# A change to a kernel

A Trainium2 kernel in raw Bass. Each change is traced through the code before it is run; then its result is given, and at the end why.

## The reference

~~~python
import numpy as np
import jax
import jax.numpy as jnp
def _softmax(x, axis=-1):
    return jax.nn.softmax(x, axis=axis)
def _gelu(x):
    return jax.nn.gelu(x, approximate=True)
def _silu(x):
    return jax.nn.silu(x)
def _sigmoid(x):
    return jax.nn.sigmoid(x)
def _layernorm(x, axis=-1, eps=1e-05):
    m = jnp.mean(x, axis=axis, keepdims=True)
    v = jnp.var(x, axis=axis, keepdims=True)
    return (x - m) / jnp.sqrt(v + eps)
def _scatter_add(tgt, idx, src, axis=0):
    return tgt.at[idx].add(src)
def _segment_sum(src, seg, n):
    return jax.ops.segment_sum(src, seg, n)
kernel_name = 'mk_gnn_ffn_d1_gnn_r8_331f6f'
def setup_inputs(seed: int=0):
    np.random.seed(seed)
    _w = jnp.asarray
    def _rec_inputs():
        import jax
        import jax.numpy as jnp
        _gk = jax.random.key(seed)
        x = -8.776e-05 + 1 * jax.random.normal(jax.random.fold_in(_gk, 1), (1250, 512), jnp.float32)
        _s = jax.random.randint(jax.random.fold_in(_gk, 2), (10000,), 0, 1250, jnp.int32)
        _d = jax.random.randint(jax.random.fold_in(_gk, 3), (10000,), 0, 1250, jnp.int32)
        _loop = jnp.arange(1250, dtype=jnp.int32)
        src = jnp.concatenate([_s, _d, _loop])
        dst = jnp.concatenate([_d, _s, _loop])
        _o = jnp.argsort(dst, stable=True)
        src = src[_o]
        dst = dst[_o]
        return (x, src, dst)
    x, src, dst = _rec_inputs()
    def _L0_gnn_setup():
        import jax, jax.numpy as jnp
        import numpy as np
        N = 1250
        D = 512
        H = 4 * D
        E = 20000
        K = 8
        DELTA = D // K
        def _gcn_conv(x, W, b, src, dst, norm, n):
            msgs = x[src] * norm[:, None]
            agg = jax.ops.segment_sum(msgs, dst, num_segments=n)
            return agg @ W + b
        key = jax.random.key(seed)
        k0, k1, k2, k3, k4, k5 = jax.random.split(key, 6)
        x_all = jax.random.normal(k0, (N, D), dtype=jnp.float32)
        edge_index = jax.random.randint(k1, (2, E), 0, N, dtype=jnp.int64)
        s1 = 1.0 / np.sqrt(D)
        s2 = 1.0 / np.sqrt(H)
        W1 = jax.random.uniform(k2, (D, H), jnp.float32, -s1, s1)
        b1 = jnp.zeros((H,), jnp.float32)
        W2 = jax.random.uniform(k3, (H, D), jnp.float32, -s2, s2)
        b2 = jnp.zeros((D,), jnp.float32)
        return {'x_all': x_all, 'max_iter': 10, 'ix': 0, 'edge_index': edge_index, 'aug_loss': 0, 'W1': W1, 'b1': b1, 'W2': W2, 'b2': b2}
    _L0_gnn_all = _L0_gnn_setup()
    _L0_gnn_in = {k: v for k, v in _L0_gnn_all.items() if k in ('W1', 'b1', 'W2', 'b2')}
    del _L0_gnn_all
    def _L0_ffn_setup():
        import jax, jax.numpy as jnp
        import numpy as np
        B, S, D = (8, 512, 512)
        E, K, M = (16, 2, 1024)
        key = jax.random.key(seed)
        ks = jax.random.split(key, 5)
        return {'x': jax.random.normal(ks[0], (B, S, D), dtype=jnp.float32), 'wg': jax.random.normal(ks[1], (D, E), dtype=jnp.float32) * D ** (-0.5), 'w0': jax.random.normal(ks[2], (E, D, M), dtype=jnp.float32) * D ** (-0.5), 'w1': jax.random.normal(ks[3], (E, D, M), dtype=jnp.float32) * D ** (-0.5), 'wo': jax.random.normal(ks[4], (E, M, D), dtype=jnp.float32) * M ** (-0.5)}
    _L0_ffn_all = _L0_ffn_setup()
    _L0_ffn_in = {k: v for k, v in _L0_ffn_all.items() if k in ('wg', 'w0', 'w1', 'wo')}
    del _L0_ffn_all
    return {'x': x, 'src': src, 'dst': dst, 'L0_gnn_W1': _L0_gnn_in['W1'], 'L0_gnn_b1': _L0_gnn_in['b1'], 'L0_gnn_W2': _L0_gnn_in['W2'], 'L0_gnn_b2': _L0_gnn_in['b2'], 'L0_ffn_wg': _L0_ffn_in['wg'], 'L0_ffn_w0': _L0_ffn_in['w0'], 'L0_ffn_w1': _L0_ffn_in['w1'], 'L0_ffn_wo': _L0_ffn_in['wo']}
def reference(x, src, dst, L0_gnn_W1, L0_gnn_b1, L0_gnn_W2, L0_gnn_b2, L0_ffn_wg, L0_ffn_w0, L0_ffn_w1, L0_ffn_wo):
    import jax
    import jax.numpy as jnp
    def _L0_gnn_ref(x_all, max_iter, ix, edge_index, aug_loss, W1, b1, W2, b2):
        import jax, jax.numpy as jnp
        import numpy as np
        N = 1250
        D = 512
        H = 4 * D
        E = 20000
        K = 8
        DELTA = D // K
        def _gcn_conv(x, W, b, src, dst, norm, n):
            msgs = x[src] * norm[:, None]
            agg = jax.ops.segment_sum(msgs, dst, num_segments=n)
            return agg @ W + b
        n = x_all.shape[0]
        loop = jnp.arange(n, dtype=edge_index.dtype)
        src = jnp.concatenate([edge_index[0], loop])
        dst = jnp.concatenate([edge_index[1], loop])
        deg = jax.ops.segment_sum(jnp.ones_like(src, dtype=x_all.dtype), dst, num_segments=n)
        dinv = jnp.where(deg > 0, jax.lax.rsqrt(deg), 0.0)
        norm = dinv[src] * dinv[dst]
        x = _gcn_conv(x_all, W1, b1, src, dst, norm, n)
        z = jax.nn.relu(x)
        z = _gcn_conv(z, W2, b2, src, dst, norm, n)
        zk = z.reshape(n, K, DELTA)
        nrm = jnp.sqrt(jnp.sum(zk * zk, axis=2, keepdims=True))
        zk = zk / jnp.maximum(nrm, 1e-12)
        return zk.reshape(n, D)
    def _L0_ffn_ref(x, wg, w0, w1, wo):
        import jax, jax.numpy as jnp
        import numpy as np
        B, S, D = (8, 512, 512)
        E, K, M = (16, 2, 1024)
        gate_logits = jnp.einsum('bsd,de->bse', x, wg)
        top_vals, top_idx = jax.lax.top_k(gate_logits, K)
        top_w = jax.nn.softmax(top_vals.astype(jnp.float32), axis=-1).astype(x.dtype)
        dense_w = jnp.sum(jax.nn.one_hot(top_idx, E, dtype=x.dtype) * top_w[..., None], axis=-2)
        out = jnp.zeros_like(x)
        for e in range(E):
            h = jax.nn.silu(x @ w0[e]) * (x @ w1[e])
            out = out + dense_w[..., e:e + 1] * (h @ wo[e])
        return out
    edge_index = jnp.stack([src, dst])
    x = x + _L0_gnn_ref(_layernorm(x, axis=-1), 10, 0, edge_index, 0, L0_gnn_W1, L0_gnn_b1, L0_gnn_W2, L0_gnn_b2)
    x = x + _L0_ffn_ref(_layernorm(x, axis=-1)[None], L0_ffn_wg, L0_ffn_w0, L0_ffn_w1, L0_ffn_wo)[0]
    return x
_drawn_inputs = setup_inputs
def setup_inputs(seed=0):
    import zlib
    import numpy as np
    out = dict(_drawn_inputs(seed))
    spreads = {'L0_gnn_b1': (0.0, 0.1), 'L0_gnn_b2': (0.0, 0.1)}
    factors = {}
    for name, (base, spread) in spreads.items():
        noise = np.random.default_rng([zlib.crc32(name.encode()), seed]).standard_normal(out[name].shape)
        drawn = base * np.exp(spread * noise) if base else spread * noise
        out[name] = jnp.asarray(drawn.astype(out[name].dtype))
    for name, factor in factors.items():
        out[name] = (out[name] * factor).astype(out[name].dtype)
    return out
~~~

## The kernel

This version passes the check below. Parts that the changes do not touch are left out, as marked.

~~~python
from contextlib import ExitStack
import concourse.bass as bass
from concourse import mybir
F32 = mybir.dt.float32
F32R = mybir.dt.float32r
F16 = mybir.dt.float16
BF16 = mybir.dt.bfloat16
I32 = mybir.dt.int32
ALU = mybir.AluOpType
ACT = mybir.ActivationFunctionType
AX_X = mybir.AxisListType.X
P = 128
GROUP = 64
LN_EPS = 1e-5
NORM_EPS = 1e-12
SLOTS = 224
SB = SLOTS - P
NO_NODE = 1300
Y_RING = 3
def gnn_moe_kernel(nc, x, src, dst, W1, b1, W2, b2, wg, w0, w1, wo, out):
    N, D = x.shape
    H = W1.shape[1]
    NE = src.shape[0]
    X, _, M = w0.shape
    NT = -(-N // P)
    NP = NT * P
    LAST = N - (NT - 1) * P
    KT, HT, MT = D // P, H // P, M // P
    G = D // GROUP
    ET = -(-NE // P)
# ... lines 31 to 33 left out
    U = 4
    EC = ET + 2 * U
    BMAX = (2 * N + X * SLOTS) // SLOTS
    NIDX = BMAX + 1
    BPE = -(-N // SLOTS)
    NCH = [(0, 512), (512, 512), (1024, NP - 1024)]
    CCH = [(0, 512), (512, 512), (1024, N - 1024)]
    ZC = 256
# ... lines 42 to 51 stand in the diff
            return ctx.enter_context(nc.sbuf_tensor(name, shape, dt))
        def sem(name):
            return ctx.enter_context(nc.semaphore(name))
        ARENA = 192512
        arena = ctx.enter_context(nc.sbuf_tensor("arena", [P, ARENA], mybir.dt.uint8))
        arena_base = nc.sbuf_base - ARENA
        def at(name, offset, shape, dt=F32):
            return nc.alloc_sbuf_tensor_at(name, shape, dt, offset=arena_base + offset)
        CT = at("CT", 0, [P, NT, NP])
        CTr = at("CTr", 0, [P, NT, NP], F32R)
        erow = at("erow", 0, [P, 4, P], I32)
# ... lines 63 to 97 left out
        xt = at("xt", 51200, [P, NT, D])
        zn = at("zn", 71680, [P, 2, D])
        sq = at("sq", 75776, [P, 2, D])
        x_re = at("x_re", 79872, [P, 2, D])
        xn2 = at("xn2", 83968, [P, 2, D])
        xnT = at("xnT", 88064, [P, D])
# ... lines 104 to 109 stand in the diff
        raw = at("raw", 146432, [P, 3, KT * 512])
        xT_r = at("xT_r", 171008, [P, KT, SLOTS], F32R)
        hT_r = at("hT_r", 174592, [P, MT, SLOTS], F32R)
        hT_l = at("hT_l", 181760, [P, MT, SLOTS], F32R)
        hT_b = at("hT_b", 188928, [P, MT, SLOTS], BF16)
        sil = at("sil", 92160, [P, 2, SLOTS])
        h_f = at("h_f", 93952, [P, 2, SLOTS])
        grow = at("grow", 95744, [P, 2, D])
        ysb = at("ysb", 99840, [P, 2, D])
        xT_b = at("xT_b", 83968, [P, KT, SLOTS], BF16)
        xT_l = at("xT_l", 85760, [P, KT, SLOTS], BF16)
# ... lines 121 to 129 left out
        ones = sb("ones", [P, P])
        upper = sb("upper", [P, P])
# ... lines 132 to 134 left out
        span_c = sb("span_c", [P, 4])
        run_table = sb("run_table", [1, 3, 16], I32)
        mv = sb("mv", [P, NT, 2])
# ... lines 138 to 140 left out
        crowded = sb("crowded", [1, 2], I32)
        small = sb("small", [P, 12, NT])
        dinv = sb("dinv", [P, NT])
        scl = sb("scl", [P, NT])
        b1c = sb("b1c", [P, HT])
# ... lines 146 to 163 stand in the diff
        idx_now = sb("idx_now", [P, 2], I32)
        ps = ctx.enter_context(nc.psum_tensor("ps", [P, 8, 512], F32))
        consts = sem("consts")
        zero_set = sem("zero_set")
        y_zeroed = sem("y_zeroed")
# ... lines 169 to 176 left out
        span_ready = sem("span_ready")
# ... lines 178 to 186 left out
        rsqrt_in, rsqrt_out = sem("rsqrt_in"), sem("rsqrt_out")
# ... lines 188 to 212 left out
        y_split = sem("y_split")
# ... lines 214 to 219 left out
        gate_ps = sem("gate_ps")
        st_xn = [sem("st_xn0"), sem("st_xn1")]
        exp_in = sem("exp_in")
        exp_out = sem("exp_out")
        routes = sem("routes")
# ... lines 225 to 233 stand in the diff
        xT_done = sem("xT_done")
        ld_raw = [sem(f"ld_raw{i}") for i in range(3)]
        prep_act, prep_dve, prep_pool = sem("prep_act"), sem("prep_dve"), sem("prep_pool")
        xT_round = sem("xT_round")
        wo_used = sem("wo_used")
# ... lines 239 to 256 left out
        FIRST = [W0A, W1A, W0B, W1B]
        EACH = [WOA, WOB, W0A, W1A, W0B, W1B]
        RAW_SLOTS = 3
# ... lines 260 to 263 left out
        FREE = [
            lambda b: lambda e: e.wait_ge(wo_used, b + 1),
            lambda b: lambda e: e.wait_ge(yb_ps, b + 1),
            lambda b: lambda e: e.wait_ge(gu_ps, b * MT + MT // 2),
            lambda b: lambda e: e.wait_ge(gu_ps, b * MT + MT // 2),
# ... lines 269 to 275 stand in the diff
                    engine.value_load(run_table[0:1, 2, bass.ds(t, 1)], min_val=0, max_val=(NT - 1) * -(-ET // U)))
        def edge_column(first, i, j):
            return nc.s_assert_within(first + i * U + j, 0, EC - 2, skip_runtime_bounds_check_because="the last group ends at EC or before")
        block = ctx.enter_context(nc.Block())
        @block.sync
        def _(sp):
# ... lines 282 to 291 left out
            sp.dma_start(x_in[0:LAST, NT - 1, :], x[(NT - 1) * P:N, :]).then_inc(ld_x, 16)
            sp.dma_start(b1c[:, :], b1.rearrange("(h p) -> p h", p=P), allow_slow_non_contiguous=True).then_inc(ld_small, 16)
            sp.dma_start(b2b[:, :], b2.rearrange("(a d) -> a d", a=1).broadcast_to([P, D])).then_inc(ld_small, 16)
            sp.dma_start(wgs[:, :, :], wg.rearrange("(k p) e -> p k e", p=P)).then_inc(ld_small, 16)
            sp.wait_ge(zero_set, 1)
            sp.dma_start(y_rows[X * SLOTS:BMAX * SLOTS, :].rearrange("(p j) d -> p j d", p=SLOTS // 2),
                         zero_row[0:SLOTS // 2, :].unsqueeze(1).broadcast_to([SLOTS // 2, 2 * (BMAX - X), D])).then_inc(y_zeroed, 16)
            def load_group(g):
                sp.dma_start(raw1[:, :, :], W1[:, bass.ds(g * (HQ * P), HQ * P)].rearrange("(k p) h -> p k h", p=P)).then_inc(ld_w1, 16)
                sp.dma_start(raw2[:, :, :], W2[bass.ds(g * (HQ * P), HQ * P), :].rearrange("(h p) d -> p h d", p=P)).then_inc(ld_w2, 16)
# ... lines 302 to 310 left out
            sp.wait_ge(y_split, NT)
# ... lines 312 to 329 left out
            with sp.Fori(0, n_blocks) as b:
                own = sp.value_load(block_expert[0:1, bass.ds(b, 1)], min_val=0, max_val=X - 1)
                nxt = sp.value_load(block_expert[0:1, bass.ds(b + 1, 1)], min_val=0, max_val=X - 1)
                for i, piece in enumerate(EACH):
                    slot = (len(FIRST) + i) % RAW_SLOTS
                    before = (FIRST + EACH)[:len(FIRST) + i - RAW_SLOTS + 1]
                    if before[-1] in BY_DVE:
                        sp.wait_ge(prep_dve, b * count(EACH, BY_DVE) + count(before, BY_DVE))
                    if before[-1] in BY_POOL:
                        sp.wait_ge(prep_pool, b * count(EACH, BY_POOL) + count(before, BY_POOL) + 1)
                    sp.dma_start(raw[:, slot, :].rearrange("p (k m) -> p k m", m=512),
                                 piece[2](own if i < 2 else nxt)).then_inc(ld_raw[slot], 16)
            for t in range(NT):
                sp.wait_ge(comb, t + 1)
                n = P if t < NT - 1 else LAST
                sp.dma_start(out[t * P:t * P + n, :], xt[0:n, t, :]).then_inc(st_out, 16)
            sp.wait_ge(st_out, 16 * NT)
        @block.gpsimd
        def _(pool):
            g = nc.gpsimd
            g.memset(erow[:, :, :], NO_NODE).then_inc(edge_pad, 1)
            g.iota(iota_n[:, :], pattern=[[1, NP]], base=0, channel_multiplier=0,
                   allow_small_or_imprecise_dtypes=True).then_inc(consts, 1)
            g.memset(ident[:, :], 0.0).then_inc(consts, 1)
            g.memset(ones[:, :], 1.0).then_inc(consts, 1)
            g.memset(upper[:, :], 1.0).then_inc(consts, 1)
            g.memset(valid[:, :], 1.0).then_inc(consts, 1)
            g.memset(loops[:, :], 0.0).then_inc(consts, 1)
            g.memset(minus_half[:, :], -0.5).then_inc(consts, 1)
            pool.wait_ge(consts, 7)
            g.affine_select(out=ident[:, :], in_=ident[:, :], compare_op=ALU.not_equal, fill=1.0, base=0,
                            pattern=[[-1, P]], channel_multiplier=1).then_inc(consts, 1)
            g.affine_select(out=upper[:, :], in_=upper[:, :], compare_op=ALU.is_ge, fill=0.0, base=-1,
                            pattern=[[1, P]], channel_multiplier=-1).then_inc(consts, 1)
            g.affine_select(out=valid[:, :], in_=valid[:, :], compare_op=ALU.is_ge, fill=0.0, base=N - 1,
                            pattern=[[-P, NT]], channel_multiplier=-1).then_inc(consts, 1)
            pool.wait_ge(consts, 10)
            g.tensor_copy(ident_h, ident[:, :]).then_inc(consts, 1)
            g.memset(ecol[:, :, ET:EC], NO_NODE).then_inc(consts, 1)
            for q in range(2):
                g.iota(tlo[:, q, :], pattern=[[P, NT]], base=q * (P - 1), channel_multiplier=0,
# ... lines 371 to 408 stand in the diff
            n_blocks = pool.value_load(block_expert[0:1, 33:34], min_val=2, max_val=BMAX)
            def fetch(b):
                pool.wait_ge(g_trans, b + 1)
                g.tensor_copy(idx_now[:, 0:1], idx_all[:, 0, bass.ds(b, 1)]).then_inc(idx_ready, 1)
                g.tensor_copy(idx_now[0:SB, 1:2], idx_all[0:SB, 1, bass.ds(b, 1)]).then_inc(idx_ready, 1)
                pool.wait_ge(idx_ready, b * 2 + 2)
                hold(0)
                g.indirect_dma_start(out=grow[:, 0, :], out_offset=None, in_=xn_rows,
                                     in_offset=bass.IndirectOffsetOnAxis(ap=idx_now[:, 0:1], axis=0)).then_inc(gath_a, 16)
                g.indirect_dma_start(out=grow[0:SB, 1, :], out_offset=None, in_=xn_rows,
                                     in_offset=bass.IndirectOffsetOnAxis(ap=idx_now[0:SB, 1:2], axis=0)).then_inc(gath_b, 16)
            def rest(piece, stream, b):
                m, half, _ = piece
                pool.wait_ge(prep_act, b * len(EACH) + stream + 1)
                g.tensor_tensor(w_l[:, m, half, :], raw[:, stream % RAW_SLOTS, :],
                                w_r[:, m, half, :].bitcast(F32), ALU.subtract).then_inc(prep_pool, 1)
            fetch(0)
            rest(W1B, 3, 0)
            with pool.Fori(0, n_blocks) as b:
                fetch(b + 1)
# ... lines 429 to 434 stand in the diff
            for t in range(NT):
                n = P if t < NT - 1 else LAST
                if t >= Y_RING:
                    pool.wait_ge(comb, t - Y_RING + 1)
                for k in range(2):
                    g.indirect_dma_start(out=ygath[0:n, t % Y_RING, k, :], out_offset=None, in_=y_rows,
                                         in_offset=bass.IndirectOffsetOnAxis(ap=sloti[0:n, k, t:t + 1], axis=0)
                                         ).then_inc(ygat[t % Y_RING], 16)
        @block.scalar
        def _(act):
            s = nc.scalar
            def c_tile(t, par):
# ... lines 447 to 449 left out
                s.activation(crow[:, par, 0:N], ps[:, 3 * par:3 * par + 3, :].rearrange("p a n -> p (a n)")[:, 0:N],
                             ACT.Copy, accum_out=deg[:, bass.ds(t, 1)]).then_inc(c_row, 1)
# ... lines 452 to 560 left out
            with act.Fori(0, n_blocks) as b:
# ... lines 562 to 574 left out
                act.dma_start(y_rows[bass.ds(b * SLOTS, P), :], ysb[:, 0, :]).then_inc(st_ya, 16)
                act.dma_start(y_rows[bass.ds(b * SLOTS + P, SB), :], ysb[0:SB, 1, :]).then_inc(st_yb, 16)
        @block.vector
        def _(v):
            V = nc.vector
            steps = [0]
            def then(ins):
                steps[0] += 1
                ins.then_inc(dve, 1)
                v.wait_ge(dve, steps[0])
# ... lines 585 to 599 left out
            v.wait_ge(consts, CONSTS)
            for q in range(2):
                V.tensor_scalar(rel[:, q, :], tlo[:, 1, :], spans[:, 0, q:q + 1], None, ALU.is_ge)
                then(V.tensor_scalar(rel[:, 2 + q, :], tlo[:, 0, :], spans[:, 1, q:q + 1], None, ALU.is_le))
            V.tensor_tensor(rel[:, 0:2, :], rel[:, 0:2, :], rel[:, 2:4, :], ALU.mult).then_inc(rel_ready, 1)
# ... lines 605 to 607 left out
            v.wait_ge(rel_t, 1)
            for q in range(2):
                then(V.tensor_tensor(jval[0:NT, q, 0:ET], ps[0:NT, 1, 0:ET], jidx[0:NT, q, 0:ET], ALU.mult))
                then(V.tensor_reduce(span_c[0:NT, q:q + 1], jval[0:NT, q, 0:ET], AX_X, ALU.max))
            then(V.tensor_scalar(span_c[0:NT, 1:2], span_c[0:NT, 1:2], -1.0, 256.0, ALU.mult, ALU.add))
# ... lines 613 to 620 stand in the diff
            then(V.tensor_copy(dst_h[:, :], ecol[:, 1, :]))
            with v.Fori(0, NT) as t:
                first, groups, base = read_run(v, t)
                with v.Fori(0, groups) as i:
                    g = base + i
                    for j in range(0, U, 2):
                        v.wait_ge(oh_free, g * 2 + (j // 2 + 1))
                        V.tensor_tensor(oh_dst[:, bass.ds(g % 2 * (U * P) + j * P, 2 * P)].rearrange("p (j n) -> p j n", j=2),
                                        iota_n[:, bass.ds(t * P, P)].unsqueeze(1).broadcast_to([P, 2, P]),
                                        dst_h[:, bass.ds(edge_column(first, i, j), 2)].unsqueeze(2).broadcast_to([P, 2, P]),
                                        ALU.is_equal)
                        for k in (j, j + 1):
                            last = V.tensor_scalar(oh_src[:, bass.ds(g % 2 * (U * NP) + k * NP, N)], iota_n[:, 0:N],
                                                   ecol[:, 0, bass.ds(edge_column(first, i, k), 1)], None, ALU.is_equal)
                        last.then_inc(oh_ready, 1)
            v.wait_ge(ln_squared, NT)
            V.tensor_scalar(small[:, 1, :], ln_sq[:, :], 1.0 / D, LN_EPS, ALU.mult, ALU.add).then_inc(rsqrt_in, 1)
            v.wait_ge(c_row, NT + 2)
            V.tensor_reduce(most[:, 0:1], deg[:, :], AX_X, ALU.max).then_inc(crowd_in, 1)
            V.tensor_scalar(small[:, 2, :], deg[:, :], 1.0, None, ALU.max).then_inc(rsqrt_in, 1)
            v.wait_ge(rsqrt_out, 2)
            for t in range(NT):
                V.tensor_scalar(diag[:, t * P:(t + 1) * P], ident[:, :], dinv[:, t:t + 1], None,
                                ALU.mult).then_inc(diag_ready, 1)
            V.tensor_tensor(scl[:, :], dinv[:, :], small[:, 0, :], ALU.mult).then_inc(scl_ready, 1)
# ... lines 646 to 649 left out
            def make_xs(t):
                if t >= 3:
                    v.wait_ge(xs_ready, t - 2)
                V.tensor_scalar(xs_f[:, t % 3, :], x_in[:, t, :], ln_neg[:, t:t + 1], scl[:, t:t + 1], ALU.add,
                                ALU.mult).then_inc(xs_made, 1)
            def split_xs(t):
                v.wait_ge(xs_round, t + 1)
                V.tensor_tensor(xs_l[:, t, :], xs_f[:, t % 3, :], xs_r[:, t, :].bitcast(F32), ALU.subtract).then_inc(xs_ready, 1)
# ... lines 658 to 687 left out
            for lo, w in NCH:
                for m in range(KT):
                    v.wait_ge(agg_ps, n + 1)
                    V.tensor_tensor(agg_f[:, n % 2, 0:w], ps[:, n % 8, 0:w], dinv_row[:, lo:lo + w],
                                    ALU.mult).then_inc(agg_scaled, 1)
# ... lines 693 to 695 left out
                    V.tensor_tensor(agg_l[:, m, lo:lo + w], agg_f[:, n % 2, 0:w], agg_r[:, m, lo:lo + w].bitcast(F32),
                                    ALU.subtract).then_inc(agg_done, 1)
                    n += 1
            def hidden(g, c):
                for h in range(HQ):
# ... lines 701 to 704 left out
                    V.tensor_tensor(z_l[:, c % 2, h, :], z_f[:, h, :], z_r[:, c % 2, h, :].bitcast(F32),
                                    ALU.subtract).then_inc(z_done, 1)
            def add_up(g, c):
                for t in (2 * c, 2 * c + 1):
                    v.wait_ge(y_ps, g * NT + (t + 2))
                    V.tensor_tensor(yacc[:, t, :], ps[:, 4 + t % 4, :], yacc[:, t, :], ALU.add).then_inc(y_done, 1)
                    if isinstance(g, int):
                        v.wait_ge(y_round, t + 1)
                        V.scalar_tensor_tensor(y_l[:, t, :], yacc[:, t, :], dinv[:, t:t + 1], y_r[:, t, :].bitcast(F32),
                                               ALU.mult, ALU.subtract).then_inc(y_split, 1)
# ... lines 715 to 726 left out
                add_up(HG - 1, c - 1)
            add_up(HG - 1, NZ - 1)
            v.wait_ge(ld_small, 48)
            def take_z(t):
                v.wait_ge(o_ps, t + 1)
# ... lines 732 to 761 stand in the diff
            c3 = c16[:, :].rearrange("p (t e) -> p t e", e=X)
            over = lambda ap: ap.unsqueeze(2).broadcast_to([P, NT, X])
            then(V.tensor_copy(gate[:, 0, :], ps[:, 5, 0:LW]))
            for k in range(2):
                then(V.tensor_reduce(tops[:, k, :], g3(k), AX_X, ALU.max))
                then(V.tensor_tensor(g3(2), g3(k), over(tops[:, k, :]), ALU.is_equal))
                then(V.tensor_tensor(g3(3), g3(2), c3, ALU.mult))
                then(V.tensor_reduce(tops[:, 7, :], g3(3), AX_X, ALU.max))
                then(V.tensor_tensor(g3(4 + k), c3, over(tops[:, 7, :]), ALU.is_equal))
                if k == 0:
# ... lines 772 to 807 stand in the diff
            then(V.tensor_reduce(bef[0:1, 0:32], bt, AX_X, ALU.add))
            then(V.tensor_scalar(bef[0:1, 0:32], bef[0:1, 0:32], float(X - 1), None, ALU.min))
# ... lines 810 to 815 stand in the diff
                m, half, _ = piece
                lo, hi = (0, KT * 512) if part is None else (part * KT * 256, (part + 1) * KT * 256)
                if part in (None, 0):
                    v.wait_ge(ld_raw[stream % RAW_SLOTS], (b * (len(EACH) // RAW_SLOTS) + stream // RAW_SLOTS + 1) * 16)
                    free(v)
                ins = V.tensor_copy(w_b[:, m, half, lo:hi], raw[:, stream % RAW_SLOTS, lo:hi])
                if piece not in BY_POOL:
                    if part in (None, 1):
                        v.wait_ge(prep_act, b * len(EACH) + stream + 1)
                    if part is None:
                        ins = V.tensor_tensor(w_l[:, m, half, :], raw[:, stream % RAW_SLOTS, :],
                                              w_r[:, m, half, :].bitcast(F32), ALU.subtract)
# ... lines 828 to 832 left out
            def take_xT(b):
# ... lines 834 to 837 left out
                V.tensor_tensor(xT_l[:, :, P:SLOTS], ps[:, 1, 0:KT * SB].rearrange("p (k n) -> p k n", k=KT),
                                xT_r[:, :, P:SLOTS].bitcast(F32), ALU.subtract).then_inc(xT_done, 1)
# ... lines 840 to 842 left out
            with v.Fori(0, n_blocks) as b:
                for m in range(MT):
                    v.wait_ge(silu_done, b * MT + m + 1)
                    V.tensor_tensor(h_f[:, m % 2, :], ps[:, 4 + m % 2, 0:SLOTS], sil[:, m % 2, :], ALU.mult).then_inc(h_done, 1)
# ... lines 847 to 851 left out
                    V.tensor_tensor(hT_l[:, m, :], h_f[:, m % 2, :], hT_r[:, m, :].bitcast(F32), ALU.subtract).then_inc(h_split, 1)
# ... lines 853 to 866 left out
        def _(pe):
            T = nc.tensor
            pe.wait_ge(consts, CONSTS)
            pe.wait_ge(edge_rows, 1)
            for q in range(4):
                last = T.transpose(ps[:, 0, q * P:(q + 1) * P], erowf[:, q, :], ident[:, :])
# ... lines 873 to 877 left out
            for j, (c, rhs) in enumerate(((1, ident), (2, ident), (2, upper))):
                last = T.matmul(ps[0:1, 1, 16 * j:16 * j + NT], span_c[0:NT, c:c + 1], rhs[0:NT, 0:NT],
# ... lines 880 to 882 left out
            def count_edges(par, g, start):
                for j in range(U):
                    if j % 2 == 0:
                        pe.wait_ge(oh_ready, g * 2 + (j // 2 + 1))
                    for q, (lo, w) in enumerate(CCH):
                        last = T.matmul(ps[:, 3 * par + q, 0:w], oh_dst[:, bass.ds(g % 2 * (U * P) + j * P, P)],
# ... lines 889 to 892 left out
            def run_of(t):
                groups = pe.value_load(run_table[0:1, 1, bass.ds(t, 1)], min_val=2, max_val=-(-ET // U))
# ... lines 895 to 906 left out
            def turn(t, par):
                pe.wait_ge(c_row, t + 3)
                for q, n in enumerate((4, 4, 2)):
                    pe.wait_ge(ct_done, t * 3 + max(q, 1))
                    for a in range(n):
                        k = 4 * q + a
                        last = T.transpose(ps[:, 6 + q % 2, a * P:(a + 1) * P], crow[:, par, k * P:(k + 1) * P], ident[:, :])
# ... lines 914 to 927 left out
            for q, (lo, w) in enumerate(NCH):
                last = T.matmul(ps[:, 4 + q, 0:w], ones[:, :], diag[:, lo:lo + w], start=True, stop=True)
# ... lines 930 to 932 left out
            def aggregate_in(parts, counts, as_type):
                for q, (lo, w) in enumerate(NCH):
# ... lines 935 to 938 left out
                    for k in range(NT):
# ... lines 940 to 943 left out
                        for m in range(KT):
                            for part in parts:
                                last = T.matmul(ps[:, (q * KT + m) % 8, 0:w], as_type(part[:, k, m * P:(m + 1) * P]), counts[:, k, lo:lo + w],
# ... lines 947 to 953 left out
            def layer_1(g, c):
                nodes = slice(c * ZC, (c + 1) * ZC)
                for h in range(HQ):
                    cols = slice(h * P, (h + 1) * P)
                    for k in range(KT):
                        for w, a in ((W1_r, agg_r), (W1_b, agg_l), (W1_l, agg_b)):
                            last = T.matmul(ps[:, (c * HQ + h) % 4, 0:ZC], w[:, k, cols], a[:, k, nodes],
                                            start=k == 0 and w is W1_r, stop=k == KT - 1 and w is W1_l)
                    last.then_inc(z_ps, 1)
            def layer_2(g, c):
                pe.wait_ge(z_done, g * (NZ * HQ) + ((c + 1) * HQ + 2))
                for a in range(2):
                    t = 2 * c + a
                    pe.wait_ge(y_done, g * NT + max(t - 3, 0) + 1)
                    for h in range(HQ):
                        for z, w in ((z_r, W2_r), (z_l, W2_r), (z_b, W2_l)):
                            last = T.matmul(ps[:, 4 + t % 4, :], z[:, c % 2, h, a * P:(a + 1) * P], w[:, h, :],
                                            start=h == 0 and z is z_r, stop=h == HQ - 1 and z is z_b)
                    last.then_inc(y_ps, 1)
# ... lines 973 to 984 left out
            def gate_tile(t):
                pe.wait_ge(xn_done, t + 1)
                for k in range(KT):
                    last = T.transpose(ps[:, 3 + t % 2, k * P:(k + 1) * P], xn2[:, t % 2, k * P:(k + 1) * P], ident[:, :])
                last.then_inc(xnT_ps, 1)
                pe.wait_ge(xnT_done, t + 1)
                for k in range(KT):
# ... lines 992 to 1004 stand in the diff
                    last.then_inc(o_ps, 1)
                    if t >= 2:
                        gate_tile(t - 2)
            with pe.If(is_crowded == 0):
                aggregate_out((y_r, y_l), CTr, lambda part: part)
            with pe.Else():
                aggregate_out((y_r, y_l), CT, lambda part: part.bitcast(F32))
# ... lines 1012 to 1019 stand in the diff
                for k in range(KT):
                    T.transpose(ps[:, 0, k * P:(k + 1) * P], grow[:, 0, k * P:(k + 1) * P], ident[:, :])
                for k in range(KT):
                    last = T.transpose(ps[:, 1, k * SB:(k + 1) * SB], grow[0:SB, 1, k * P:(k + 1) * P], ident[0:SB, 0:SB])
                last.then_inc(g_trans, 1)
# ... lines 1025 to 1027 left out
            with pe.Fori(0, n_blocks) as b:
                pe.wait_ge(xT_done, b + 1)
                for m in range(MT):
# ... lines 1031 to 1037 left out
                    for mat, bank in ((0, 2), (1, 4)):
                        for k in range(KT):
                            cols = slice(k * HM + col, k * HM + col + P)
                            for w, a in ((w_r, xT_r), (w_b, xT_l), (w_l, xT_b)):
                                last = T.matmul(ps[:, bank + m % 2, 0:SLOTS], w[:, mat, half, cols], a[:, k, :],
                                                start=k == 0 and w is w_r, stop=k == KT - 1 and w is w_l)
                    last.then_inc(gu_ps, 1)
                turn_rows(b + 1)
                pe.wait_ge(yb_done, b * 2 + 2)
                for m in range(MT):
# ... lines 1048 to 1053 left out
                    for bank, lo, n in ((6, 0, P), (7, P, SB)):
                        for h, w in ((hT_r, w_r), (hT_l, w_r), (hT_b, w_l)):
                            last = T.matmul(ps[0:n, bank, :], h[:, m, lo:lo + n], w[:, 2, half, j * D:(j + 1) * D],
# ... lines 1057 to 1076 left out
~~~

## The check

Each version is built for the chip and then run in the instruction-level simulator with its race detector on. The run must end, and the outputs must be finite and agree with the reference within bounds. A version can fail by a data race, a semaphore race, a deadlock, NaN or inf, wrong values, a read of memory that it has not written, or a refusal by the build. The simulator fills memory that was never written with NaN and refuses most reads of bytes that still belong to an earlier tile.

## Change 1, to the kernel above

~~~diff
--- before.py
+++ after.py
@@ -42,10 +42,10 @@
     NZ = NP // ZC
     HQ = 2
     HG = HT // HQ
+    ROUND = 1.5 * 2 ** 23
     COUNT_MAX = 4095
     assert NT == 10 and KT == 4 and MT == 8 and 0 < EB <= P and NE > 3 * P
     xn_rows = nc.dram_tensor("xn_rows", [N, D], F32).ap()
-    slot_token = nc.dram_tensor("slot_token", [NIDX * SLOTS, 1], I32).ap()
     y_rows = nc.dram_tensor("y_rows", [BMAX * SLOTS, D], F32).ap()
     with ExitStack() as ctx:
         def sb(name, shape, dt=F32):
@@ -104,6 +104,9 @@
         LW = NT * X
         gate = at("gate", 71680, [P, 12, LW])
         btab = at("btab", 79360, [1, 32, X])
+        etab = at("etab", 81408, [P, X, X])
+        oh_place = at("oh_place", 90112, [P, 2 * NT, SLOTS], F16)
+        oh_block = at("oh_block", 99072, [P, 2 * NT, 32], F16)
         w_r = at("w_r", 0, [P, 3, 2, KT * 512], F32R)
         w_l = at("w_l", 105472, [P, 3, 2, KT * 512], BF16)
         w_b = at("w_b", 130048, [P, 2, 2, KT * 512], BF16)
@@ -146,18 +149,26 @@
         b1_now = sb("b1_now", [P, HQ])
         b2b = sb("b2b", [P, D])
         wgs = sb("wgs", [P, KT, X])
-        nsm = sb("nsm", [P, 8, G])
+        pow_in = sb("pow_in", [P, G + 1])
+        pow_out = sb("pow_out", [P, G + 1])
         c16 = sb("c16", [P, LW])
         valid = sb("valid", [P, NT])
-        tok = sb("tok", [P, NT], I32)
+        tok = sb("tok", [P, NT])
+        routed = sb("routed", [P, (NT + 1) * X], F16)
+        upper_h = sb("upper_h", [P, P], F16)
+        ones_h = sb("ones_h", [P, P], F16)
+        before = sb("before", [P, X, X])
+        place = sb("place", [P, SLOTS], F16)
+        rank = sb("rank", [P, 2, NT])
+        first_block = sb("first_block", [P, 2, NT])
+        part = sb("part", [P, 3, 2, NT])
         rt = sb("rt", [P, 10, X])
         slotf = sb("slotf", [P, 2, NT])
         sloti = sb("sloti", [P, 2, NT], I32)
         tops = sb("tops", [P, 8, NT])
-        bidx = sb("bidx", [1, 32])
+        bidx = sb("bidx", [P, 32])
         block_expert = sb("block_expert", [1, 34], I32)
         bef = sb("bef", [1, 34])
-        zeros_i = sb("zeros_i", [P, 64], I32)
         idx_all = sb("idx_all", [P, 2, NIDX], I32)
         credit = sb("credit", [P, 16])
         held = sb("held", [P, 2])
@@ -225,9 +236,7 @@
         rank_ps = sem("rank_ps")
         slots_ready = sem("slots_ready")
         blocks_ready = sem("blocks_ready")
-        list_zero = sem("list_zero")
-        list_done = sem("list_done")
-        idx_loaded = sem("idx_loaded")
+        place_ready, slots_ps, rows_known = sem("place_ready"), sem("slots_ps"), sem("rows_known")
         idx_ready = sem("idx_ready")
         gath_a, gath_b = sem("gath_a"), sem("gath_b")
         g_trans = sem("g_trans")
@@ -269,7 +278,7 @@
             lambda b: lambda e: e.wait_ge(gu_ps, b * MT + MT),
             lambda b: lambda e: e.wait_ge(gu_ps, b * MT + MT),
         ]
-        CONSTS = 20
+        CONSTS = 18
         def read_run(engine, t):
             return (engine.value_load(run_table[0:1, 0, bass.ds(t, 1)], min_val=0, max_val=ET - 1),
                     engine.value_load(run_table[0:1, 1, bass.ds(t, 1)], min_val=2, max_val=-(-ET // U)),
@@ -371,38 +380,36 @@
                        allow_small_or_imprecise_dtypes=True).then_inc(consts, 1)
                 g.iota(jidx[:, q, :], pattern=[[1 - 2 * q, 256]], base=1 if q == 0 else 256, channel_multiplier=0,
                        allow_small_or_imprecise_dtypes=True).then_inc(consts, 1)
-            g.iota(tok[:, :], pattern=[[P, NT]], base=0, channel_multiplier=1).then_inc(consts, 1)
             g.iota(c16[:, :], pattern=[[0, NT], [-1, X]], base=X, channel_multiplier=0,
                    allow_small_or_imprecise_dtypes=True).then_inc(consts, 1)
             g.iota(bidx[:, :], pattern=[[1, 32]], base=0, channel_multiplier=0,
                    allow_small_or_imprecise_dtypes=True).then_inc(consts, 1)
-            g.memset(zeros_i[:, :], 0).then_inc(consts, 1)
             pool.wait_ge(consts, CONSTS)
             def rsqrt(n, where, value, width):
                 pool.wait_ge(rsqrt_in, n)
                 g.tensor_tensor(where, value, minus_half[:, 0:width], ALU.pow).then_inc(rsqrt_out, 1)
+            g.iota(tok[:, :], pattern=[[P, NT]], base=0, channel_multiplier=1,
+                   allow_small_or_imprecise_dtypes=True).then_inc(consts, 1)
+            g.iota(place[:, :], pattern=[[1, SLOTS]], base=0, channel_multiplier=0,
+                   allow_small_or_imprecise_dtypes=True).then_inc(consts, 1)
+            g.memset(before[:, :, :], 1.0).then_inc(consts, 1)
+            g.memset(routed[:, :], 0.0).then_inc(consts, 1)
+            g.tensor_copy(upper_h[:, :], upper[:, :]).then_inc(consts, 1)
+            g.tensor_copy(ones_h[:, :], ones[:, :]).then_inc(consts, 1)
+            pool.wait_ge(consts, CONSTS + 6)
+            g.tensor_tensor(tok[:, :], tok[:, :], valid[:, :], ALU.mult).then_inc(consts, 1)
+            g.affine_select(out=before[:, :, :], in_=before[:, :, :], compare_op=ALU.is_ge, fill=0.0, base=-1,
+                            pattern=[[1, X], [-1, X]], channel_multiplier=0).then_inc(consts, 1)
             rsqrt(1, small[:, 0, :], small[:, 1, :], NT)
             rsqrt(2, dinv[:, :], small[:, 2, :], NT)
             pool.wait_ge(agg_ps, KT * len(NCH))
             g.memset(yacc[:, :, :], 0.0).then_inc(yacc_zero, 1)
             for t in range(NT):
-                rsqrt(2 * t + 3, nsm[:, 2, :], nsm[:, 1, :], G)
-                rsqrt(2 * t + 4, small[:, 8, t:t + 1], small[:, 3, t:t + 1], 1)
+                rsqrt(t + 3, pow_out[:, :], pow_in[:, :], G + 1)
+            rsqrt(NT + 3, pow_out[:, G:G + 1], pow_in[:, G:G + 1], 1)
             def hold(c):
                 g.tensor_tensor(held[:, c:c + 1], ones[:, 0:1], ones[:, 0:1], ALU.mult)
-            g.dma_start(slot_token.rearrange("(p j) a -> p (j a)", p=SLOTS // 2), zeros_i[0:SLOTS // 2, 0:2 * NIDX]).then_inc(list_zero, 16)
-            pool.wait_ge(list_zero, 16)
             pool.wait_ge(slots_ready, 1)
-            for t in range(NT):
-                n = P if t < NT - 1 else LAST
-                for k in range(2):
-                    g.indirect_dma_start(out=slot_token, out_offset=bass.IndirectOffsetOnAxis(ap=sloti[0:n, k, t:t + 1], axis=0),
-                                         in_=tok[0:n, t:t + 1], in_offset=None).then_inc(list_done, 16)
-            pool.wait_ge(list_done, 16 * 2 * NT)
-            by_slot = slot_token.rearrange("(b s) a -> s (b a)", s=SLOTS)
-            g.dma_start(idx_all[:, 0, :], by_slot[0:P, :], allow_slow_non_contiguous=True).then_inc(idx_loaded, 16)
-            g.dma_start(idx_all[0:SB, 1, :], by_slot[P:SLOTS, :], allow_slow_non_contiguous=True).then_inc(idx_loaded, 16)
-            pool.wait_ge(idx_loaded, 32)
             pool.wait_ge(st_xn[0], 16 * (NT // 2))
             pool.wait_ge(st_xn[1], 16 * (NT // 2))
             pool.wait_ge(blocks_ready, 1)
@@ -429,6 +436,7 @@
                 for i, piece in enumerate(EACH):
                     if piece in BY_POOL:
                         rest(piece, len(FIRST) + i, b)
+            pool.wait_ge(rows_known, 1)
             pool.wait_ge(st_ya, n_blocks * 16 + 16)
             pool.wait_ge(st_yb, n_blocks * 16 + 16)
             hold(1)
@@ -613,8 +621,8 @@
             then(V.tensor_scalar(span_c[0:NT, 1:2], span_c[0:NT, 1:2], float(ET - 1), None, ALU.min))
             then(V.tensor_tensor(span_c[0:NT, 2:3], span_c[0:NT, 0:1], span_c[0:NT, 1:2], ALU.subtract))
             then(V.tensor_scalar(span_c[0:NT, 2:3], span_c[0:NT, 2:3], U + 1.0, U / 2 - 0.5, ALU.max, ALU.add))
-            then(V.tensor_scalar(span_c[0:NT, 3:4], span_c[0:NT, 2:3], 1.0 / U, float(1 << 23), ALU.mult, ALU.add))
-            V.tensor_scalar(span_c[0:NT, 2:3], span_c[0:NT, 3:4], -float(1 << 23), None, ALU.add).then_inc(span_ready, 1)
+            then(V.tensor_scalar(span_c[0:NT, 3:4], span_c[0:NT, 2:3], 1.0 / U, ROUND, ALU.mult, ALU.add))
+            V.tensor_scalar(span_c[0:NT, 2:3], span_c[0:NT, 3:4], -ROUND, None, ALU.add).then_inc(span_ready, 1)
             v.wait_ge(table_t, 1)
             V.tensor_copy(run_table[0:1, :, 0:NT], ps[0:1, 1, 0:48].rearrange("p (a n) -> p a n", a=3)[:, :, 0:NT]).then_inc(table_ready, 1)
             v.wait_ge(table_ready, 1)
@@ -732,30 +740,32 @@
                 V.scalar_tensor_tensor(zn[:, t % 2, :], ps[:, t % 3, :], dinv[:, t:t + 1], b2b[:, :], ALU.mult,
                                        ALU.add).then_inc(o_read, 1)
             def make_xn(t):
-                v.wait_ge(rsqrt_out, 2 * t + 4)
+                v.wait_ge(rsqrt_out, t + 4)
                 if t >= 2:
                     v.wait_ge(st_xn[t % 2], 16 * (t // 2))
                     v.wait_ge(xnT_ps, t - 1)
-                V.tensor_scalar(xn2[:, t % 2, :], xt[:, t, :], mv[:, t, 0:1], small[:, 8, t:t + 1], ALU.subtract,
+                V.tensor_scalar(xn2[:, t % 2, :], xt[:, t, :], mv[:, t, 0:1], pow_out[:, G:G + 1], ALU.subtract,
                                 ALU.mult).then_inc(xn_done, 1)
+            V.memset(pow_in[:, G:G + 1], 1.0)
             take_z(0)
             for t in range(NT):
                 z = zn[:, t % 2, :]
                 groups = z.rearrange("p (g f) -> p g f", g=G)
                 v.wait_ge(sq_out, t + 1)
-                then(V.tensor_reduce(nsm[:, 0, :], sq[:, t % 2, :].rearrange("p (g f) -> p g f", g=G), AX_X, ALU.add))
-                V.tensor_scalar(nsm[:, 1, :], nsm[:, 0, :], NORM_EPS ** 2, None, ALU.max).then_inc(rsqrt_in, 1)
+                then(V.tensor_reduce(pow_in[:, 0:G], sq[:, t % 2, :].rearrange("p (g f) -> p g f", g=G), AX_X, ALU.add))
+                V.tensor_scalar(pow_in[:, 0:G], pow_in[:, 0:G], NORM_EPS ** 2, None, ALU.max).then_inc(rsqrt_in, 1)
+                if t + 1 < NT:
+                    take_z(t + 1)
+                v.wait_ge(rsqrt_out, t + 3)
                 if t >= 1:
                     make_xn(t - 1)
-                if t + 1 < NT:
-                    take_z(t + 1)
-                v.wait_ge(rsqrt_out, 2 * t + 3)
-                then(V.tensor_tensor(groups, groups, nsm[:, 2, :].unsqueeze(2).broadcast_to([P, G, GROUP]), ALU.mult))
+                then(V.tensor_tensor(groups, groups, pow_out[:, 0:G].unsqueeze(2).broadcast_to([P, G, GROUP]), ALU.mult))
                 v.wait_ge(ld_xre[t % 2], 16 * (t // 2 + 1))
                 then(V.tensor_tensor(xt[:, t, :], x_re[:, t % 2, :], z, ALU.add))
                 then(V.bn_stats(st6[:, t, :], xt[:, t, :]))
                 then(V.bn_aggr(mv[:, t, :], st6[:, t, :]))
-                V.tensor_scalar(small[:, 3, t:t + 1], mv[:, t, 1:2], LN_EPS, None, ALU.add).then_inc(rsqrt_in, 1)
+                last = V.tensor_scalar(pow_in[:, G:G + 1], mv[:, t, 1:2], LN_EPS, None, ALU.add)
+            last.then_inc(rsqrt_in, 1)
             make_xn(NT - 1)
             v.wait_ge(gate_ps, NT)
             g3 = lambda j: gate[:, j, :].rearrange("p (t e) -> p t e", e=X)
@@ -772,36 +782,40 @@
                     then(V.scalar_tensor_tensor(gate[:, 1, :], gate[:, 4, :], -3.0e38, gate[:, 0, :], ALU.mult, ALU.add))
             V.tensor_tensor(tops[:, 2, :], tops[:, 1, :], tops[:, 0, :], ALU.subtract).then_inc(exp_in, 1)
             then(V.tensor_tensor(gate[:, 6, :], gate[:, 4, :], gate[:, 5, :], ALU.add))
-            V.tensor_tensor(g3(7), g3(6), over(valid[:, :]), ALU.mult).then_inc(routes, 1)
+            V.tensor_tensor(routed[:, 0:LW].rearrange("p (t e) -> p t e", e=X), g3(6), over(valid[:, :]), ALU.mult).then_inc(routes, 1)
             v.wait_ge(exp_out, 1)
             then(V.tensor_scalar(tops[:, 4, :], tops[:, 3, :], 1.0, None, ALU.add))
             then(V.reciprocal(tops[:, 5, :], tops[:, 4, :]))
             then(V.tensor_tensor(tops[:, 6, :], tops[:, 5, :], tops[:, 3, :], ALU.mult))
+            twice = lambda ap: ap.unsqueeze(1).broadcast_to([P, 2, LW])
+            chosen = gate[:, 4:6, :]
+            g4 = lambda ap: ap.rearrange("p k (t e) -> p k t e", e=X)
             v.wait_ge(rank_ps, 1)
-            then(V.tensor_copy(gate[:, 8, :], ps[:, 7, 0:LW]))
-            then(V.memset(rt[:, 0, :], 0.0))
-            for t in range(NT):
-                then(V.tensor_tensor(gate[:, 9, t * X:(t + 1) * X], ps[:, 6, t * X:(t + 1) * X], rt[:, t % 2, :], ALU.add))
-                then(V.tensor_tensor(rt[:, (t + 1) % 2, :], ps[:, 7, t * X:(t + 1) * X], rt[:, t % 2, :], ALU.add))
-            tot = rt[:, NT % 2, :]
-            then(V.memset(rt[:, 2, :], 1.0))
-            for m in range(1, BPE):
-                then(V.tensor_scalar(rt[:, 3, :], tot, float(m * SLOTS), None, ALU.is_gt))
-                then(V.tensor_tensor(rt[:, 2, :], rt[:, 2, :], rt[:, 3, :], ALU.add))
-            cur, nxt, sh = 4, 5, 1
-            then(V.tensor_copy(rt[:, cur, :], rt[:, 2, :]))
-            while sh < X:
-                V.tensor_copy(rt[:, nxt, 0:sh], rt[:, cur, 0:sh])
-                then(V.tensor_tensor(rt[:, nxt, sh:X], rt[:, cur, sh:X], rt[:, cur, 0:X - sh], ALU.add))
-                cur, nxt, sh = nxt, cur, 2 * sh
-            ends = rt[:, cur, :]
-            then(V.tensor_tensor(rt[:, 6, :], ends, rt[:, 2, :], ALU.subtract))
-            then(V.tensor_scalar(rt[:, 7, :], rt[:, 6, :], float(SLOTS), None, ALU.mult))
-            then(V.tensor_tensor(g3(10), g3(9), rt[:, 7, :].unsqueeze(1).broadcast_to([P, NT, X]), ALU.add))
-            for k in range(2):
-                then(V.tensor_tensor(g3(11), g3(10), g3(4 + k), ALU.mult))
-                then(V.tensor_reduce(slotf[:, k, :], g3(11), AX_X, ALU.add))
-            V.tensor_copy(sloti[:, :, :], slotf[:, :, :]).then_inc(slots_ready, 1)
+            then(V.tensor_copy(rt[:, 0, :], ps[:, 6, LW:LW + X]))
+            then(V.tensor_tensor(gate[:, 7:9, :], chosen, twice(ps[:, 6, 0:LW]), ALU.mult))
+            then(V.tensor_reduce(rank[:, :, :], g4(gate[:, 7:9, :]), AX_X, ALU.add))
+            def rounded(out, value, tmp):
+                then(V.tensor_scalar(tmp, value, ROUND, None, ALU.add))
+                then(V.tensor_scalar(out, tmp, -ROUND, None, ALU.add))
+            then(V.tensor_scalar(rt[:, 1, :], rt[:, 0, :], 1.0 / SLOTS, 0.5 - 0.5 / SLOTS, ALU.mult, ALU.add))
+            rounded(rt[:, 2, :], rt[:, 1, :], rt[:, 3, :])
+            then(V.tensor_scalar(rt[:, 2, :], rt[:, 2, :], 1.0, None, ALU.max))
+            then(V.tensor_tensor(etab[:, :, :], before[:, :, :], rt[:, 2, :].unsqueeze(1).broadcast_to([P, X, X]), ALU.mult))
+            then(V.tensor_reduce(rt[:, 4, :], etab[:, :, :], AX_X, ALU.add))
+            then(V.tensor_tensor(g4(gate[:, 7:9, :]), g4(chosen), rt[:, 4, :].unsqueeze(1).unsqueeze(1).broadcast_to([P, 2, NT, X]), ALU.mult))
+            then(V.tensor_reduce(first_block[:, :, :], g4(gate[:, 7:9, :]), AX_X, ALU.add))
+            then(V.tensor_scalar(part[:, 0, :, :], rank[:, :, :], 1.0 / SLOTS, 0.5 / SLOTS - 0.5, ALU.mult, ALU.add))
+            rounded(part[:, 0, :, :], part[:, 0, :, :], part[:, 1, :, :])
+            then(V.tensor_tensor(part[:, 1, :, :], first_block[:, :, :], part[:, 0, :, :], ALU.add))
+            then(V.scalar_tensor_tensor(part[:, 2, :, :], part[:, 0, :, :], -float(SLOTS), rank[:, :, :], ALU.mult, ALU.add))
+            for t in range(NT):
+                for k in range(2):
+                    j = 2 * t + k
+                    V.tensor_scalar(oh_place[:, j, :], place[:, :], part[:, 2, k, t:t + 1], None, ALU.is_equal)
+                    V.tensor_scalar(oh_block[:, j, :], bidx[:, :], part[:, 1, k, t:t + 1], tok[:, t:t + 1], ALU.is_equal,
+                                    ALU.mult).then_inc(place_ready, 1)
+            then(V.tensor_tensor(rt[:, 5, :], rt[:, 4, :], rt[:, 2, :], ALU.add))
+            ends = rt[:, 5, :]
             bt = btab[:, :, :]
             then(V.tensor_tensor(bt, bidx[0:1, :].unsqueeze(2).broadcast_to([1, 32, X]),
                                  ends[0:1, :].unsqueeze(1).broadcast_to([1, 32, X]), ALU.is_ge))
@@ -810,6 +824,11 @@
             then(V.tensor_copy(bef[0:1, 32:33], ends[0:1, X - 1:X]))
             then(V.tensor_copy(bef[0:1, 33:34], ends[0:1, X - 1:X]))
             V.tensor_copy(block_expert[0:1, :], bef[0:1, :]).then_inc(blocks_ready, 1)
+            v.wait_ge(slots_ps, 1)
+            V.tensor_copy(idx_all[:, 0, :], ps[:, 7, 0:NIDX])
+            V.tensor_copy(idx_all[0:SB, 1, :], ps[0:SB, 1, 0:NIDX]).then_inc(slots_ready, 1)
+            then(V.scalar_tensor_tensor(slotf[:, :, :], first_block[:, :, :], float(SLOTS), rank[:, :, :], ALU.mult, ALU.add))
+            V.tensor_copy(sloti[:, :, :], slotf[:, :, :]).then_inc(rows_known, 1)
             v.wait_ge(blocks_ready, 1)
             n_blocks = v.value_load(block_expert[0:1, 33:34], min_val=2, max_val=BMAX)
             def rest_piece(piece, stream, b, free, part=None):
@@ -992,13 +1011,14 @@
                     last = T.matmul(ps[:, 5, t * X:(t + 1) * X], xnT[:, k * P:(k + 1) * P], wgs[:, k, :],
                                     start=k == 0, stop=k == KT - 1)
                 last.then_inc(gate_ps, 1)
-            pe.wait_ge(y_split, NT)
             pe.wait_ge(ld_small, 48)
             def aggregate_out(parts, counts, as_type):
                 for t in range(NT):
                     if t >= 3:
                         pe.wait_ge(o_read, t - 2)
                     for k in range(NT):
+                        if t == 0:
+                            pe.wait_ge(y_split, k + 1)
                         for part in parts:
                             last = T.matmul(ps[:, t % 3, :], counts[:, k, t * P:(t + 1) * P], as_type(part[:, k, :]),
                                             start=k == 0 and part is parts[0], stop=k == NT - 1 and part is parts[-1])
@@ -1012,8 +1032,17 @@
             gate_tile(NT - 2)
             gate_tile(NT - 1)
             pe.wait_ge(routes, 1)
-            T.matmul(ps[:, 6, 0:LW], upper[:, :], gate[:, 7, :], start=True, stop=True)
-            T.matmul(ps[:, 7, 0:LW], ones[:, :], gate[:, 7, :], start=True, stop=True).then_inc(rank_ps, 1)
+            T.matmul(ps[:, 6, 0:LW + X], upper_h[:, :], routed[:, :], start=True, stop=False)
+            for t in range(NT):
+                T.matmul(ps[:, 6, (t + 1) * X:(NT + 1) * X].rearrange("p (t e) -> p t e", e=X), ones_h[:, :],
+                         routed[:, t * X:(t + 1) * X].unsqueeze(1).broadcast_to([P, NT - t, X]), start=False, stop=False)
+            T.matmul(ps[:, 6, 0:(NT + 1) * X].rearrange("p (t e) -> p t e", e=X), ones_h[:, :],
+                     routed[:, LW:LW + X].unsqueeze(1).broadcast_to([P, NT + 1, X]), start=False, stop=True).then_inc(rank_ps, 1)
+            for j in range(2 * NT):
+                pe.wait_ge(place_ready, j + 1)
+                T.matmul(ps[:, 7, 0:32], oh_place[:, j, 0:P], oh_block[:, j, :], start=j == 0, stop=j == 2 * NT - 1)
+                last = T.matmul(ps[0:SB, 1, 0:32], oh_place[:, j, P:SLOTS], oh_block[:, j, :], start=j == 0, stop=j == 2 * NT - 1)
+            last.then_inc(slots_ps, 1)
             def turn_rows(b):
                 pe.wait_ge(gath_a, b * 16 + 16)
                 pe.wait_ge(gath_b, b * 16 + 16)
~~~

### Trace

1. Hunks in order.
 - Adds `ROUND`; drops `slot_token`.
 - Adds arena views `etab`, `oh_place`, `oh_block`.
 - SBUF names: `nsm` and `zeros_i` go; `pow_in`, `pow_out`, `routed`, `upper_h`, `ones_h`, `before`, `place`, `rank`, `first_block`, `part` come; `tok` becomes F32; `bidx` takes 128 rows.
 - Semaphores: `list_*` and `idx_loaded` go; `place_ready`, `slots_ps`, `rows_known` come; `CONSTS` 20 to 18.
 - Pool: new constants, one pow per tile, no scatter through DRAM, a wait on `rows_known`.
 - Vector: `ROUND` in the span code, a pipelined norm loop, new routing, `idx_all` from PSUM.
 - PE: `y_split` waits moved into tile 0; bank 6 ranks, banks 7 and 1 slot lists.

2. `CONSTS`. Pool increments: seven, then three selects (10), `ident_h` and the `ecol` memset (12), four iotas (16), `c16` and `bidx` (18). The six extras are issued only after Pool has seen 18, so a wait for 18 cannot be met by them. `pool.wait_ge(consts, CONSTS + 6)` needs all 24. Both counts are exact.

3. Does anyone wait for the last two increments, the `tok` product and the `before` select? No wait for 26 is printed. Both precede `rsqrt(1, ...)` on Pool, and Vector waits on `rsqrt_out` before reading either. The Trainium skill says each Q7 core is strict FIFO, while consecutive Pool instructions are no barrier between cores. `rsqrt(1)` spans all 128 partitions, so its completion includes each core's turn after its earlier shares. The other four buffers are covered by Pool's own wait for 24. Ordered.

4. Pow counts. `rsqrt_in` is 2 before the loop. Tile 0 raises it to 3, matching `rsqrt(t + 3)`; tile 5 to 8; tile 9 to 12; the `last.then_inc` after the loop to 13 = `NT + 3`. `make_xn(t-1)` in trip t wants `rsqrt_out` t+3, just waited for; `make_xn(9)` wants 13. `pow_in[:, G]` is memset to 1.0 for tile 0, so all nine columns are written before the first read. Column 8 written at the end of trip t-1 is processed in trip t and read by `make_xn(t - 1)`, the right tile.

5. Could Pool overwrite `pow_out` early, or Vector `pow_in`? Pool's next pow needs the next `rsqrt_in`, raised after this trip's two `pow_out` reads on Vector. Vector rewrites `pow_in[:, 0:G]` only after `rsqrt_out` t+3. Both directions close. `minus_half` width: it already serves 10 columns; 9 fit.

6. `take_z(t + 1)` now precedes `make_xn(t - 1)`: a cycle? For t=5, `take_z(6)` needs PE tile 6, which follows `gate_tile(3)` after tile 5; that needs `xn_done` 4, from `make_xn(3)` in trip 4. No cycle. `zn[6 % 2]` was last read by Square of tile 4, passed by `sq_out` 5, and by Vector itself.

7. The `y_split` move. Tile 0 of `aggregate_out` waits for k+1 before each k, ending at 10, so later tiles are covered. It writes bank 0 while `add_up` still reads banks 4 to 7. Banks 0 to 3 belonged to layer 1; the last `layer_2` waits on `z_done`, raised after the hidden tiles were taken. Gate tiles use banks 3, 4 and 5 only after tile 2, when all ten splits are done.

8. Arena bytes. `etab` 81408 to 82432 lies in `x_re` (79872 to 83968), whose loads Vector has consumed. `oh_place` is 20·224·2 = 8960, 90112 to 99072; `oh_block` 1280, to 100352. `xnT` ends at 90112, `gate` at 79360, `btab` at 81408. `sil`, `h_f`, `grow`, `ysb` overlap the one-hots. Does a gather hit `grow` while PE reads them? `fetch(0)` follows `slots_ready`, raised after `slots_ps`, raised by the last PE read. `sil`, `h_f` and `ysb` depend on that gather. Tenants in lines 121 to 129 are not printed. SBUF names grow by about 2.3 KB; the total cannot be formed.

9. Rank matmuls. `upper_h` has 1 for p < i, giving the prefix within a tile into 0:176 with `start=True`. Tile t's ones-matmul adds to blocks t+1 to 10: t=0 covers 160 columns, t=5 80, t=9 16. Block 10 thus holds totals, as `routed[:, 160:176]` is zero from the memset. All later matmuls find their bits set and add; the last adds zero over all 176 and carries `stop=True`. Fp16 zeros and ones are exact, sums are fp32. One PSUM input per Vector operation.

10. Arithmetic. Block count: 224 gives 1.4978 → 1; 225 gives 1.502 → 2; 0 is raised to 1. Floor: rank 223 gives 0.498 → 0, 224 gives 0.502 → 1. `before[e1, e2]` is 1 for e2 < e1, so the reduce is the exclusive prefix, and `ends` adds the block count. The span code keeps unit spacing at 1.5·2^23. The 4-D operands have three free dims, the three-pattern limit.

11. Slot lists. For j = 0, 9, 19, `place_ready` reaches j+1 after both one-hots, in Vector order. Token 1249 is exact in fp16; scalars are both F32. Do padding rows of tile 9 pollute? Their `tok` is 0 and comparisons yield 0 or 1, so they add 0. Empty slots sum to 0, as the old zero fill did. BMAX = 27, NIDX = 28, 32 columns suffice. Output rows 96:128 of bank 1 are neither written nor read, and `idx_all[0:SB, 1]` matches the fetch.

12. Banks 7 and 1: bank 1's last tile was 7, read before `gate_ps`. `turn_rows(0)` rewrites bank 1 only after `gath_a`, hence after Vector's copies. Removed waits: `slots_ready` now guards `idx_all`; `sloti` is guarded by `rows_known` before the final gathers.

13. Names: `part` and `before` recur as function-local names in printed lines (`for part in parts`, the sync engine's `before`), which do not touch Vector's use. An assignment in unprinted Vector lines cannot be judged.

14. Nothing found. The riskiest new access is the one-hot storage under `grow`, closed by `slots_ps` then `slots_ready`; next is `tok`, closed by Pool order before `rsqrt_out`. The forecast is a pass.

Verdict before the run: it passes the check (chance of passing: 83 in 100).

### Result

The version passed the check.

## Why change 1 passed

A near version gave wrong values:

~~~text
output 0 (1250, 512): relative error 3.309e-01 (under 2e-2 is asked for); farthest at (261, 391): 0.10025370121002197 for 2.872483730316162
~~~

From that version to this one:

~~~diff
--- before.py
+++ after.py
@@ -43,4 +43,5 @@
     HQ = 2
     HG = HT // HQ
+    ROUND = 1.5 * 2 ** 23
     COUNT_MAX = 4095
     assert NT == 10 and KT == 4 and MT == 8 and 0 < EB <= P and NE > 3 * P
@@ -621,6 +622,6 @@
             then(V.tensor_tensor(span_c[0:NT, 2:3], span_c[0:NT, 0:1], span_c[0:NT, 1:2], ALU.subtract))
             then(V.tensor_scalar(span_c[0:NT, 2:3], span_c[0:NT, 2:3], U + 1.0, U / 2 - 0.5, ALU.max, ALU.add))
-            then(V.tensor_scalar(span_c[0:NT, 3:4], span_c[0:NT, 2:3], 1.0 / U, float(1 << 23), ALU.mult, ALU.add))
-            V.tensor_scalar(span_c[0:NT, 2:3], span_c[0:NT, 3:4], -float(1 << 23), None, ALU.add).then_inc(span_ready, 1)
+            then(V.tensor_scalar(span_c[0:NT, 3:4], span_c[0:NT, 2:3], 1.0 / U, ROUND, ALU.mult, ALU.add))
+            V.tensor_scalar(span_c[0:NT, 2:3], span_c[0:NT, 3:4], -ROUND, None, ALU.add).then_inc(span_ready, 1)
             v.wait_ge(table_t, 1)
             V.tensor_copy(run_table[0:1, :, 0:NT], ps[0:1, 1, 0:48].rearrange("p (a n) -> p a n", a=3)[:, :, 0:NT]).then_inc(table_ready, 1)
@@ -795,6 +796,6 @@
             then(V.tensor_reduce(rank[:, :, :], g4(gate[:, 7:9, :]), AX_X, ALU.add))
             def rounded(out, value, tmp):
-                then(V.tensor_scalar(tmp, value, float(1 << 23), None, ALU.add))
-                then(V.tensor_scalar(out, tmp, -float(1 << 23), None, ALU.add))
+                then(V.tensor_scalar(tmp, value, ROUND, None, ALU.add))
+                then(V.tensor_scalar(out, tmp, -ROUND, None, ALU.add))
             then(V.tensor_scalar(rt[:, 1, :], rt[:, 0, :], 1.0 / SLOTS, 0.5 - 0.5 / SLOTS, ALU.mult, ALU.add))
             rounded(rt[:, 2, :], rt[:, 1, :], rt[:, 3, :])
~~~

The tightest place is the floor that turns a token's rank into a block offset: `part[:, 0, :, :]` gets rank/224 + 0.5/224 - 0.5, and `rounded` adds and removes a constant so that the fp32 write does the rounding. The Trainium skill gives VectorE fp32 compute; the spacing rule is fp32 arithmetic. Rank 0 gives -0.4978, a negative input. With `ROUND = 1.5 * 2 ** 23` the sum stays between 2^23 and 2^24, where spacing is 1 on both sides, so the result is 0.

The near version added `float(1 << 23)`. A negative input then lands below 2^23, where spacing is 0.5: rank 0 becomes 8388607.5 and returns -0.5. Ranks 0 to 55 (value at most -0.2522) all do so; rank 56 (-0.2478) returns 0. The block number is then fractional, `oh_block`'s `ALU.is_equal` against the integers of `bidx` never holds, and the slot list keeps 0. `sloti` comes from `rank` and `first_block`, so it still names that slot, whose row was computed for token 0. That fits the message: finite, relative error 3.309e-01. That element (261, 391) belongs to such a rank is likely; the message does not say.

The trace in hindsight. The forecast was right. Step 10 was the deciding step, but it tested the floor only at ranks 223 and 224 and the count at 0, 224 and 225. It never tried rank 0, the negative input for which 1.5·2^23 matters, so the sharpest risk was passed by. Step 14 instead ranked the one-hot storage under `grow` as riskiest. Step 7 rested on left-out lines of `hidden`; step 8 left the tenants in unprinted arena lines and the SBUF total open, and step 13 left unprinted name assignments open. The pass settles those for the simulator and the build; a chip was not run.

To carry over. When a change rounds by adding and subtracting a large constant, test the most negative input as well as the integer boundaries: fp32 spacing halves just below 2^23.
